# A change to a kernel

A Trainium2 kernel in raw Bass. Each change is traced through the code before it is run; then its result is given, and at the end why.

## The inputs

From the reference program:

~~~python
kernel_name = 'mk_conv_attn_hybrid_d2_conv_nchw512_r2_e72106'
~~~

The reference program's inputs, by name, type and shape:

~~~text
x: float32 [4, 256, 32, 32]
L0_conv_wq: float32 [32, 256]
L0_conv_bq: float32 [32]
L0_conv_wk: float32 [32, 256]
L0_conv_bk: float32 [32]
L0_conv_wv: float32 [256, 256]
L0_conv_bv: float32 [256]
L0_conv_gamma: float32 [1]
L1_attn_W1: float32 [256, 256]
L1_attn_W2: float32 [256, 256]
L1_attn_bias: float32 [256]
L1_ffn_expert_sel: float32 [32, 256]
L1_ffn_keys: float32 [32, 256, 64]
L1_ffn_values: float32 [32, 64, 256]
~~~

## The kernel

This version passes the check below. Parts that the changes do not touch are left out, as marked.

~~~python
import concourse.bass as bass
from concourse import mybir
from contextlib import ExitStack
F32 = mybir.dt.float32
F32R = mybir.dt.float32r
BF16 = mybir.dt.bfloat16
I32 = mybir.dt.int32
U32 = mybir.dt.uint32
ALU = mybir.AluOpType
ACT = mybir.ActivationFunctionType
AX = mybir.AxisListType
P = 128
B, C, H, W = 4, 256, 32, 32
HW = H * W
N = B * HW
TB = HW // P
NT = N // P
CH = C // P
QK = C // 8
# ... lines 20 to 25 stand in the diff
ID, WEIGHT, MEAN = C, C + 1, C + 2
HALF = P // 2
QUARTER = P // 4
SLOT_TILES = -(-(2 * N + NE * (QUARTER - 1)) // P)
MIN_FULL = (2 * N - NE * (P - 1)) // P
GROUP = 4
NB = 4
XB = 8
# ... lines 34 to 46 left out
DRAIN_WARM = 3
PLAN_WARM = 8
# ... lines 49 to 54 stand in the diff
END_COPY = 6
LAST_FULL = 4
Q_STEP, K_STEP = 2, 3
def attention_moe(nc, x_cm, x_key, x_tok, wqk4, bqk4, wvT, bv, gamma, w1, w2, bias, selT, keys, values, out):
    slots_d = nc.dram_tensor("slot_rows", [NE * CAP + P, ROW], F32, kind="Internal").ap()
    with ExitStack() as ctx:
        def sb(name, shape, dt=F32):
            return ctx.enter_context(nc.sbuf_tensor(name, shape, dt))
        def ps(name, shape, dt=F32):
            return ctx.enter_context(nc.psum_tensor(name, shape, dt))
        def sem(name):
            return ctx.enter_context(nc.semaphore(name))
        wqk = sb("wqk", [P, CH, 5 * QK])
        bqk = sb("bqk", [4 * QK, 2])
        wv = sb("wv", [P, CH, C])
        gbv = sb("gbv", [P, C])
# ... lines 71 to 77 stand in the diff
        ident = sb("ident", [P, P])
        band = sb("band", [P, 2 * P])
        band_r = sb("band_r", [P, 2 * P], F32R)
# ... lines 81 to 91 left out
        pad_rows = sb("pad_rows", [P, BLK, ROW])
        half_neg = sb("half_neg", [P, 1])
        xc_or_xin = sb("xc_or_xin", [P, max(2 * CH * HW, NB * GROUP * ROW)])
        xc = xc_or_xin[:, 0:2 * CH * HW].rearrange("p (b a n) -> p b a n", b=2, a=CH)
# ... lines 96 to 109 stand in the diff
        rstd1 = sb("rstd1", [P, 2, 3])
        u1 = sb("u1", [P, 2, C])
        uT_hi = sb("uT_hi", [P, 2, CH, P], F32R)
        uT_lo = sb("uT_lo", [P, 2, CH, P], F32R)
        z_hi = sb("z_hi", [P, 3, C], F32R)
# ... lines 115 to 124 stand in the diff
        u2T = sb("u2T", [P, 2, CH, P])
        ex = sb("ex", [P, 2, NE])
# ... lines 127 to 132 left out
        seen = sb("seen", [P, NE], BF16)
        spot = sb("spot", [P, 2, NE])
        picked = sb("picked", [P, 2, 2, NE])
        slot = sb("slot", [P, RB, 2], I32)
        full_i = sb("full_i", [P, NE], I32)
        lists = sb("lists", [P, 4, NE])
        rest = sb("rest", [P, NE])
        over_half = sb("over_half", [P, NE])
# ... lines 141 to 148 stand in the diff
        next_e = sb("next_e", [P, 4, NE])
        padr = sb("padr", [P, NE])
# ... lines 151 to 171 left out
        junk = t1.rearrange("p b n -> p (b n)")[:, 0:16 * NE].rearrange("p (n c e) -> p n c e", n=2, c=2)
        sched_i = u1[0:4, 0, 0:P].bitcast(I32)
# ... lines 174 to 180 stand in the diff
        uT = prob.rearrange("p b j v -> p b (j v)").rearrange("p b (k a n) -> p b k a n", k=GROUP, a=CH)
        kk = k_s.rearrange("p b g j v -> p b (g j v)")
        kk_two = kk[:, :, 0:GROUP * CH * HID].rearrange("p b (w a n) -> p b w a n", w=GROUP // 2, a=CH)
        kk_half = kk.rearrange("p b (k a n) -> p b k a n", k=GROUP, a=CH)
# ... lines 185 to 191 stand in the diff
        yb = vT[:, :, :, :].rearrange("p a (b k) n -> p (a b) k n", k=GROUP)
        X = ps("X", [P, 2048])
        bank = [X[:, i * 512:(i + 1) * 512] for i in range(4)] + [ps(f"bank{i}", [P, 512])[:, :] for i in range(4, 8)]
        E = X.rearrange("p (w c) -> p w c", w=WT)[:, :, 0:KB * W]
# ... lines 196 to 200 left out
        av_p = bank[7][:, 0:C]
        v_p = bank[7][:, C:2 * C]
        first_k_p, first_q_p = [bank[4], bank[5]], bank[6][:, 0:TB * H]
# ... lines 204 to 211 left out
        ld_wqk, ld_bqk, ld_first = sem("ld_wqk"), sem("ld_bqk"), [sem(f"ld_first{c}") for c in range(2)]
        ld_wv, ld_wmix, ld_bcast, ld_keys = sem("ld_wv"), sem("ld_wmix"), sem("ld_bcast"), sem("ld_keys")
        ld_xc = [sem(f"ld_xc{i}") for i in range(2)]
        ld_xk = sem("ld_xk")
        ld_xt = [sem(f"ld_xt{i}") for i in range(4)]
        pick_step, next_step, spare_done, warm_ready = sem("pick_step"), sem("next_step"), sem("spare_done"), sem("warm_ready")
        const_raw, const_done, gbv_done = sem("const_raw"), sem("const_done"), sem("gbv_done")
        k_spread = sem("k_spread")
        q_mm, k_mm, q_out, k_out, v_mm, v_out = sem("q_mm"), sem("k_mm"), sem("q_out"), sem("k_out"), sem("v_mm"), sem("v_out")
# ... lines 221 to 227 stand in the diff
        z_ended, end_clear = [sem(f"z_ended{i}") for i in range(2)], sem("end_clear")
        mv2_done, ve2_done, rstd2_done = sem("mv2_done"), sem("ve2_done"), sem("rstd2_done")
        u2_done, u2_copied, u2T_mm, u2T_out = sem("u2_done"), sem("u2_copied"), sem("u2T_mm"), sem("u2T_out")
        lg_mm, ex_done, ex1_done, sig_done = sem("lg_mm"), sem("ex_done"), sem("ex1_done"), sem("sig_done")
        top_done, topi_done, hot_done = sem("top_done"), sem("topi_done"), sem("hot_done")
        hotb_done, pos_mm, seen_done, spot_done = sem("hotb_done"), sem("pos_mm"), sem("seen_done"), sem("spot_done")
        picked_done, slot_done, cols_done = sem("picked_done"), sem("slot_done"), sem("cols_done")
        scattered = [sem(f"scattered{i}") for i in range(RB)]
        cnt_mm, plan, padr_done = sem("cnt_mm"), sem("plan"), sem("padr_done")
        sched_done, sched_mm, sched_out = sem("sched_done"), sem("sched_mm"), sem("sched_out")
        ld_rows = [sem(f"ld_rows{i}") for i in range(XB)]
        nmr1_done, nmr2_done, pads_done = sem("nmr1_done"), sem("nmr2_done"), sem("pads_done")
        mean_done, rebuilt = sem("mean_done"), sem("rebuilt")
        zeroed = sem("zeroed")
        cols_out, T_mm, T_out, H_mm, hid_out = sem("cols_out"), sem("T_mm"), sem("T_out"), sem("H_mm"), sem("hid_out")
        keys_out, values_out, Y_mm, y_out = sem("keys_out"), sem("values_out"), sem("Y_mm"), sem("y_out")
        y_sent = [sem(f"y_sent{i}") for i in range(NB)]
        stored = sem("stored")
        ld_tail, tail_added, tail_stored = [sem(f"ld_tail{r}") for r in range(2)], sem("tail_added"), sem("tail_stored")
        def after(eng, s, n):
            if n > 0:
                eng.wait_ge(s, n)
# ... lines 250 to 252 left out
        GROUPS = SLOT_TILES // GROUP
        NO_PAD_GROUPS = MIN_FULL // GROUP
        WHOLE_GROUPS = (2 * N - NE * (P - QUARTER)) // P // GROUP
        QUARTER_GROUPS = GROUPS - NE * QUARTER // P // GROUP
# ... lines 257 to 272 left out
        def entries(what, n):
            if parts(n) == 4:
                at = (n - QUARTER_GROUPS) * 4 * GROUP
                return sched_i[2 * what + 1:2 * what + 2, at:at + 4 * GROUP]
            at = n * 2 * GROUP
            return sched_i[2 * what:2 * what + 1, at:at + 2 * GROUP]
# ... lines 279 to 285 left out
            return quarter_keys(n, k, r // 2)[:, :, side_of(r)]
# ... lines 287 to 293 stand in the diff
        def end_copied(t):
# ... lines 295 to 300 stand in the diff
            return s - lag if 0 <= s - lag < NT else None
        def tiles(s, lag):
            if lag not in (S_MIX, S_NORM2, S_ROUTE):
                return [s - lag] if 0 <= s - lag < NT else []
            if s - lag == NT - 2:
                return [NT - 2, NT - 1]
            return [s - lag] if 0 <= s - lag < NT - 2 else []
# ... lines 308 to 313 left out
        def h_at(t):
            return hz_at(t)[:, 0:C]
# ... lines 316 to 319 left out
        def v_no(b, j):
            return b * KB + j
# ... lines 322 to 325 left out
        def _(sp):
# ... lines 327 to 331 left out
            sp.dma_start(bqk[:, :], bqk4).then_inc(ld_bqk, 16)
# ... lines 333 to 339 stand in the diff
            sp.dma_start(sels[:, :, :], selT.rearrange(half, p=P)).then_inc(ld_wmix, 16)
            def load_key_tokens(b):
                after(sp, k_mm, k_made(b - 1) if b > 1 else 0)
                sp.dma_start(xk[:, :, :], x_key[:, b * HW:(b + 1) * HW].rearrange(half, p=P)).then_inc(ld_xk, 16)
            load_key_tokens(1)
            def spread_k(b):
                sp.wait_ge(k_out, k_made(b))
                after(sp, e_mm, TB * (b - 1))
                for c in range(WT):
                    for g in range(WT):
                        sp.dma_start(k_s[c * QK:(c + 1) * QK, b % 2, g].rearrange("p j v -> p (j v)"),
                                     k_once[g * QK:(g + 1) * QK, :]).then_inc(k_spread, 16)
            def copy_end(t):
                sp.wait_ge(z_lo_done, t + 1)
                after(sp, h_mm, t)
                for part, z in enumerate((z_hi, z_lo)):
                    sp.dma_start(z_end[part * REACH:(part + 1) * REACH, t % 2, :].bitcast(F32),
                                 z[P - REACH:P, t % 3, :].bitcast(F32)).then_inc(z_ended[t % 2], 16)
# ... lines 358 to 420 left out
        def _(pool):
# ... lines 422 to 472 left out
            g.affine_select(out=band[:, :], in_=band[:, :], compare_op=ALU.is_ge, fill=0.0, base=REACH,
                            pattern=[[-1, 2 * P]], channel_multiplier=1).then_inc(const_done, 1)
            def layer_norm_factors(t, mv_t, rstd, used, ve_done, rstd_done, nmr_done):
# ... lines 476 to 479 left out
                g.tensor_scalar(rstd[:, t % 2, 2:3], mv_t[:, 0:1], rstd[:, t % 2, 1:2], -1.0 / C,
                                ALU.mult, ALU.mult).then_inc(nmr_done, 1)
            def scatter_rows(t, r):
# ... lines 483 to 494 stand in the diff
            def send(t):
# ... lines 496 to 505 stand in the diff
                layer_norm_factors(t, mv2[:, t % 2], rstd2, u2_copied, ve2_done, rstd2_done, nmr2_done)
# ... lines 507 to 519 stand in the diff
                                    ALU.subtract).then_inc(w_lo_done, 1)
            def first_row(t):
# ... lines 522 to 570 left out
            for i in range(NB):
                pool.wait_ge(y_sent[i], all_sent(i))
            sums_d = [out[r * N:r * N + IN_PLACE, :].rearrange("(c n k) e -> c n (k e)", c=SUMS, k=SUM_ROWS) for r in range(2)]
            for c in range(SUMS):
                g.dma_start(sums_d[0][c], sums_d[1][c], accum_op=ALU.add,
                            max_dma_last_dim=4 * SUM_ROWS * C).then_inc(stored, 16)
        @block.scalar
        def _(act):
            a = nc.scalar
            def q_evac(b, src):
                act.wait_ge(q_mm, b + 1)
                after(act, e_mm, TB * (b - 1))
# ... lines 583 to 588 stand in the diff
            a.activation(unused[:, :], warm[:, 0:1], ACT.Identity)
            act.wait_ge(ld_bqk, 16)
            q_evac(0, first_q_p)
# ... lines 592 to 598 stand in the diff
                after(act, ve_done, t)
                a.activation(squares[:, :], x, ACT.Square, bias=mv_t[:, 0:1], scale=-float(C),
                             accum_out=mv_t[:, 1:2]).then_inc(mv_done, 1)
                act.wait_ge(mv_done, t + 1)
# ... lines 603 to 611 stand in the diff
                a.activation(uT_hi[:, t % 2], uT_p, ACT.Copy).then_inc(uT_hi_done, 1)
            def z_high(t):
# ... lines 614 to 617 left out
                a.activation(z_hi[:, t % 3], z_at(t), ACT.Copy).then_inc(z_hi_done, 1)
            def second_turned(t):
                act.wait_ge(u2T_mm, t + 1)
                after(act, lg_mm, t - 1)
                a.activation(u2T[:, t % 2], u2T_at(t), ACT.Copy).then_inc(u2T_out, 1)
            def logits_exp(t):
                act.wait_ge(lg_mm, t + 1)
# ... lines 625 to 636 stand in the diff
                             scale=rstd2[:, t % 2, 1:2])
                a.activation(rows[:, t % RB, 0, MEAN:MEAN + 1], mv2[:, t % 2, 0:1], ACT.Copy, scale=1.0 / C).then_inc(mean_done, 1)
            def columns_written(t):
# ... lines 640 to 645 stand in the diff
                for t in tiles(s, S_ROUTE):
                    second_turned(t)
                for t in tiles(s, S_TURN):
                    first_norm(t)
                for t in tiles(s, S_ROUTE):
# ... lines 651 to 656 stand in the diff
                    second_squares(t)
                for t in tiles(s, S_ROUTE):
                    logits_exp(t)
                if s == 0:
                    act.wait_ge(ld_wmix, 48)
                    a.activation(w12_hi[:, :, :, :], w12_as, ACT.Copy).then_inc(w_hi_done, 1)
                    act.wait_ge(const_done, 1)
                    for side in range(2):
                        a.activation(band_end[side * REACH:(side + 1) * REACH, :], band[P - REACH:P, P:2 * P], ACT.Copy)
                    a.activation(band_r[:, :], band[:, :], ACT.Copy).then_inc(band_done, 1)
# ... lines 667 to 672 stand in the diff
                    second_norm(t)
                for t in tiles(s, S_MIX):
# ... lines 675 to 680 stand in the diff
            columns_written(NT - 6)
            second_copy(NT - 5)
# ... lines 683 to 727 left out
            def residual(n):
                after(act, y_sent[n % NB], sent_before(n))
                act.wait_ge(ld_rows[n % XB], rows_loaded(n))
                for k in range(GROUP):
                    done = a.activation(yb[:, n % NB, k, :], row_buffer(n)[:, k, 0:C], ACT.Identity,
                                        bias=row_buffer(n)[:, k, MEAN:MEAN + 1], scale=row_buffer(n)[:, k, MEAN + 1:MEAN + 2])
# ... lines 734 to 736 left out
            def load_last_tile(n):
                at = entry_of(n, GROUP - 1, 0)
# ... lines 739 to 747 left out
            def keys_copied(n):
# ... lines 749 to 751 left out
                for k in range(GROUP):
                    for r in range(parts(n)):
                        done = a.activation(keys_at(n, k, r), keys_s[:, :, bass.ds(expert[entry_of(n, k, r)], 1), :].rearrange(
# ... lines 755 to 787 left out
        def _(dve):
            v = nc.vector
            def first_k_evac(c):
                dve.wait_ge(k_mm, c + 1)
                v.tensor_scalar(k_s[:, 0, :, :, c * W // 2:(c + 1) * W // 2],
                                first_k_p[c].rearrange("p (v j g) -> p g j v", g=WT, j=KB),
                                bqk[:, 0:1], None, ALU.add).then_inc(k_out, 1)
            def v_evac(b, j):
                dve.wait_ge(v_mm, v_no(b, j) + 1)
                after(dve, av_mm, TB * (b - 1))
                src = first_v_p[j % len(first_v_p)] if b == 0 else v_at(b, j)
                v.scalar_tensor_tensor(out=vT[:, b % 2, j, :], in0=src, scalar=gam[:, 0:1], in1=gbv[:, :],
# ... lines 800 to 806 stand in the diff
            def z_low(t):
                dve.wait_ge(z_hi_done, t + 1)
                v.tensor_tensor(z_lo[:, t % 3], z_at(t), z_hi[:, t % 3].bitcast(F32), ALU.subtract).then_inc(z_lo_done, 1)
# ... lines 810 to 828 stand in the diff
                v.tensor_tensor(hot[:, t % 2], iota_e[:, 0:2, :], topi[:, t % 2, 0:2].unsqueeze(2).to_broadcast([P, 2, NE]),
                                ALU.is_equal).then_inc(hot_done, 1)
            def both_chosen(t):
                dve.wait_ge(hot_done, t + 1)
                after(dve, pos_mm, t - 1)
                v.tensor_tensor(hotb[:, t % 2], hot[:, t % 2, 0], hot[:, t % 2, 1], ALU.add).then_inc(hotb_done, 1)
            def place(t):
                dve.wait_ge(pos_mm, t + 1)
                v.tensor_tensor(spot[:, t % 2], pos_at(), ebase[:, :], ALU.add).then_inc(spot_done, 1)
                if t < NT - 1:
                    v.tensor_tensor(seen[:, :], seen[:, :], hotb[:, t % 2], ALU.add).then_inc(seen_done, 1)
            def entry_rows(t):
                dve.wait_ge(spot_done, t + 1)
                v.tensor_tensor(picked[:, t % 2], hot[:, t % 2],
                                spot[:, t % 2].unsqueeze(1).to_broadcast([P, 2, NE]), ALU.mult).then_inc(picked_done, 1)
            def rows_of_slots(t):
                dve.wait_ge(picked_done, t + 1)
                after(dve, scattered[t % RB], 32 * (t // RB))
                with nc.allow_low_precision(reason="a sum of whole numbers below 2**24, written as int32"):
                    v.tensor_reduce(slot[:, t % RB], picked[:, t % 2], AX.X, ALU.add).then_inc(slot_done, 1)
            for s in range(NT):
                work = proj_work(s - 1)
                if work and s > 1:
                    v_evac(work[0], work[1])
                for t in tiles(s, S_NORM2):
                    z_low(t)
                dve.wait_ge(e_mm, s + 1)
                v.tensor_reduce(gmax[:, s % 2].rearrange("p (w j) -> p w j", w=WT), E.rearrange("p w (j v) -> p w j v", v=W),
                                AX.X, ALU.max).then_inc(max_done, 1)
                dve.wait_ge(max_done, s + 1)
                after(dve, av_mm, s - 1)
                v.tensor_tensor(prob[:, s % 2].rearrange("p (j w) v -> p w j v", w=WT), E.rearrange("p w (j v) -> p w j v", v=W),
# ... lines 861 to 867 stand in the diff
                        v_evac(0, j)
                if s == 1:
                    v_evac(1, 0)
                for t in tiles(s, S_SEND):
                    place(t)
                for t in tiles(s, S_POS):
                    chosen(t)
                for t in tiles(s, S_SEND):
                    entry_rows(t)
                for t in tiles(s, S_POS):
                    both_chosen(t)
                for t in tiles(s, S_NORM2):
# ... lines 880 to 886 left out
                for t in tiles(s, S_ROUTE):
                    dve.wait_ge(ex_done, t + 1)
                    v.tensor_scalar(ex1[:, t % 2], ex[:, t % 2], 1.0, None, ALU.add).then_inc(ex1_done, 1)
                dve.wait_ge(sum_done, s + 1)
                after(dve, prob_done, s - 1)
                v.reciprocal(ginv[:, s % 2], gsum[:, s % 2]).then_inc(inv_done, 1)
                if s == 0:
                    for j in range(BEFORE_SUM, KB):
                        v_evac(0, j)
                    dve.wait_ge(const_done, 1)
                for t in tiles(s, S_AV):
                    first_sum(t)
                for t in tiles(s, S_ROUTE):
# ... lines 900 to 902 left out
                    after(dve, cols_done, t - 3)
                    v.max(top[:, t % 4], sig[:, t % 2]).then_inc(top_done, 1)
                    dve.wait_ge(top_done, t + 1)
                    v.max_index(topi[:, t % 2], top[:, t % 4], sig[:, t % 2]).then_inc(topi_done, 1)
            def place_rows(t):
                place(t)
                entry_rows(t)
                rows_of_slots(t)
            def plus_one(t):
                dve.wait_ge(ex_done, t + 1)
                v.tensor_scalar(ex1[:, t % 2], ex[:, t % 2], 1.0, None, ALU.add).then_inc(ex1_done, 1)
# ... lines 914 to 919 left out
                v.max(top[:, t % 4], sig[:, t % 2]).then_inc(top_done, 1)
# ... lines 921 to 941 stand in the diff
            z_low(NT - 2)
# ... lines 943 to 1139 left out
        def _(pe):
            m = nc.tensor
            def first_k_proj(c):
                for a in range(CH):
                    mm = m.matmul(first_k_p[c], wqk[:, a, 0:4 * QK], xc[:, 0, a, c * 512:(c + 1) * 512],
                                  start=(a == 0), stop=(a == CH - 1))
                mm.then_inc(k_mm, 1)
            def k_proj(b):
                pe.wait_ge(ld_xk, 16 * b)
                for a in range(CH):
                    tokens = xk[:, a, :].rearrange("p (g n) -> p g n", g=WT)
                    for g in range(WT):
                        mm = m.matmul(qk_p[g * QK:(g + 1) * QK, :], wqk[:, a, 0:QK], tokens[:, g],
                                      start=(a == 0), stop=(a == CH - 1))
                mm.then_inc(k_mm, 1)
            def q_proj(b, dst):
                for a in range(CH):
                    tokens = xc[:, b % 2, a, :].rearrange("p (t w h) -> p w t h", w=WT, h=H)
                    for c in range(WT):
                        mm = m.matmul(dst[c * QK:(c + 1) * QK, :], wqk[:, a, 4 * QK:5 * QK], tokens[:, c],
                                      start=(a == 0), stop=(a == CH - 1))
                mm.then_inc(q_mm, 1)
            def v_proj(b, j, dst):
                if b > 0 and j == 0:
                    pe.wait_ge(ld_xc[b % 2], xc_loads(b))
                terms = [(xc[:, b % 2, a, j * P:(j + 1) * P], wv[:, a, :]) for a in range(CH)]
                for i, (x, w) in enumerate(terms):
                    mm = m.matmul(dst, x, w, start=(i == 0), stop=(i == len(terms) - 1))
# ... lines 1168 to 1185 left out
            def energies(t):
# ... lines 1187 to 1194 left out
                for c in range(WT):
                    for g in range(WT):
                        at = slice(c * QK, (c + 1) * QK)
                        mm = m.matmul(E[g * H:(g + 1) * H, c, :], q_s[at, b % 2, tb, :],
# ... lines 1199 to 1222 left out
            def mix(t):
# ... lines 1224 to 1229 left out
                terms = [(u, w, a) for a in range(CH) for u, w in ((uT_hi, w12_hi), (uT_hi, w12_lo), (uT_lo, w12_hi))]
                for i, (u, w, a) in enumerate(terms):
                    mm = m.matmul(hz_at(t), u[:, t % 2, a, :], w[:, a].rearrange("p s n -> p (s n)"),
                                  start=(i == 0), stop=(i == len(terms) - 1))
                mm.then_inc(hz_mm, 1)
            def second_turn(t):
# ... lines 1236 to 1241 left out
                for a in range(CH):
                    mm = m.transpose(u2T_at(t)[:, a, :], rows[:, t % RB, 0, a * P:(a + 1) * P], ident[:, :])
                mm.then_inc(u2T_mm, 1)
            def memory(t):
                pe.wait_ge(z_lo_done, t + 1)
# ... lines 1247 to 1257 stand in the diff
            def logits(t):
                pe.wait_ge(u2T_out, t + 1)
                after(pe, ex_done, t)
                for a in range(CH):
                    mm = m.matmul(lg_p, u2T[:, t % 2, a, :], sels[:, a, :], start=(a == 0), stop=(a == CH - 1))
                mm.then_inc(lg_mm, 1)
            def attend(t):
                b = t // TB
                pe.wait_ge(prob_done, t + 1)
# ... lines 1267 to 1274 stand in the diff
                after(pe, uT_lo_done, t)
                for a in range(CH):
                    mm = m.transpose(uT_p[:, a, :], u1[:, t % 2, a * P:(a + 1) * P], ident[:, :])
                mm.then_inc(uT_mm, 1)
            for s in range(NT):
                if s > 2:
                    energies(s)
                if s == S_MIX:
                    pe.wait_ge(v_out, KB + 1)
                    for _ in range(FILL_WARM):
                        m.matmul(bank[4], warm[:, 0:P], warm[:, :], start=True, stop=True)
                for t in tiles(s, S_NORM2):
# ... lines 1287 to 1295 left out
                work = proj_work(s)
# ... lines 1297 to 1359 left out
            def transposes(n):
                pe.wait_ge(ld_rows[n % XB], rows_loaded(n))
                for q in range(2):
                    if n >= 1:
                        pe.wait_ge(T_out, 2 * (n - 1) + q + 1)
                    for k in (2 * q, 2 * q + 1):
                        for a in range(CH):
                            mm = m.transpose(T_p[q][:, k % 2, a, :], row_buffer(n)[:, k, a * P:(a + 1) * P], ident[:, :])
                    mm.then_inc(T_mm, 1)
            def hidden(n):
# ... lines 1370 to 1373 left out
                if parts(n) == 1:
                    for two in range(GROUP // 2):
                        pair = slice(2 * two, 2 * two + 2)
                        for a in range(CH):
                            mm = m.matmul(H_two[n % 2][:, two], kk_two[:, n % 2, two, a, :], uT[:, n % 2, pair, a, :],
                                          start=(a == 0), stop=(a == CH - 1))
                elif parts(n) == 2:
                    for k in range(GROUP):
                        for a in range(CH):
                            mm = m.matmul(H_half[n % 2][:, k], kk_half[:, n % 2, k, a, :], uT[:, n % 2, k, a, :],
                                          start=(a == 0), stop=(a == CH - 1))
                else:
                    for k in range(GROUP):
                        for two in range(2):
                            slots = slice(two * HALF, (two + 1) * HALF)
                            for a in range(CH):
                                mm = m.matmul(H_half[n % 2][:, k, slots], quarter_keys(n, k, two)[:, a, :], uT[:, n % 2, k, a, slots],
                                              start=(a == 0), stop=(a == CH - 1))
                mm.then_inc(H_mm, 1)
            def outputs(n):
# ... lines 1394 to 1399 left out
                if parts(n) == 4:
                    for k in range(GROUP):
                        for two in range(2):
                            slots = slice(two * HALF, (two + 1) * HALF)
                            mm = m.matmul(Y_p[n % 2][k % 2][slots, k // 2, :], hT_half[:, n % 2, k, slots],
# ... lines 1405 to 1429 left out
def kernel(**inputs):
# ... lines 1431 to 1453 left out
    args = [nc.dram_tensor(k, v.shape, mybir.dt.from_np(v.dtype), kind="ExternalInput").ap() for k, v in laid.items()]
    args.append(nc.dram_tensor("out", [2 * N, C], F32, kind="ExternalOutput").ap())
# ... lines 1456 to 1459 left out
~~~

## The check

Each version is built for the chip and then run in the instruction-level simulator with its race detector on. The run must end, and the outputs must be finite and agree with the reference within bounds. A version can fail by a data race, a semaphore race, a deadlock, NaN or inf, wrong values, a read of memory that it has not written, or a refusal by the build. The simulator fills memory that was never written with NaN and refuses most reads of bytes that still belong to an earlier tile.

## Change 1, to the kernel above

~~~diff
--- before.py
+++ after.py
@@ -20,6 +20,7 @@
 WT = P // H
 KB = W // WT
 REACH = 32
+BIAS_AT = (2 * REACH, 3 * REACH)
 NE, HID = 32, 64
 CAP = N + P
 ROW = C + 4
@@ -49,6 +50,7 @@
 FIRST_WARM = 9
 WARM = 14
 PADROW = 2 * N
+SPLIT = KB // 2
 S_AV, S_TURN, S_MIX, S_NORM2, S_ROUTE, S_POS, S_SEND = 1, 2, 3, 4, 5, 6, 7
 LAST = S_SEND
 RB = 5
@@ -71,7 +73,7 @@
         gam = sb("gam", [P, 1])
         w12_hi = sb("w12_hi", [P, CH, 2, C], F32R)
         w12_lo = sb("w12_lo", [P, CH, 2, C], F32R)
-        biasb = sb("biasb", [P, C])
+        bias_rows = sb("bias_rows", [P, C], F32R)
         sels = sb("sels", [P, CH, NE])
         keys_s = sb("keys_s", [P, CH, NE, HID])
         values_s = sb("values_s", [P, NE, C])
@@ -96,14 +98,14 @@
         q_s = sb("q_s", [P, 2, TB, H])
         k_s = sb("k_s", [P, 2, WT, KB, W])
         k_once = sb("k_once", [P, KB * W])
+        bias_s = k_once
         vT = sb("vT", [P, 2, KB, C])
         xt = sb("xt", [P, 4, C])
         prob = sb("prob", [P, 2, KB * WT, W])
         gmax = sb("gmax", [P, 2, WT * KB])
         gsum = sb("gsum", [P, 2, WT * KB])
         ginv = sb("ginv", [P, 2, WT * KB])
-        t1 = sb("t1", [P, 3, C])
-        t1b = sb("t1b", [P, 3, C])
+        t1 = sb("t1", [P, 4, C])
         squares = sb("squares", [P, C])
         eps_col = sb("eps_col", [P, 1])
         mv1 = sb("mv1", [P, 2, 2])
@@ -115,10 +117,14 @@
         z_lo = sb("z_lo", [P, 3, C], F32R)
         z_end = sb("z_end", [P, 2, C], F32R)
         band_end = sb("band_end", [P, P], F32R)
-        t2 = sb("t2", [P, NT, C])
-        w12 = t2[:, NT - 2 * CH:].rearrange("p (s a) n -> p s a n", s=2)
-        xk = t2[:, NT - 2 * CH - TB:NT - 2 * CH].rearrange("p (a k) n -> p a (k n)", a=CH)
-        w12_as = t2[:, NT - 2 * CH:].rearrange("p (s a) n -> p a s n", s=2)
+        with nc.sbuf_tensor("p_hi", [P, SPLIT * P], F32R) as p_hi, nc.sbuf_tensor("p_lo", [P, SPLIT * P], F32R) as p_lo, \
+                nc.sbuf_tensor("v_hi", [P, 2, SPLIT, C], F32R) as v_hi, nc.sbuf_tensor("v_lo", [P, 2, SPLIT, C], F32R) as v_lo:
+            pass
+        t2_room = sb("t2_room", [P, NT, C])
+        t2 = t2_room[:, NT - 4:]
+        w12 = t2[:, :].rearrange("p (s a) n -> p s a n", s=2)
+        xk = t2_room[:, NT - 4 - TB:NT - 4].rearrange("p (a k) n -> p a (k n)", a=CH)
+        w12_as = t2[:, :].rearrange("p (s a) n -> p a s n", s=2)
         mv2 = sb("mv2", [P, 2, 2])
         rstd2 = sb("rstd2", [P, 2, 3])
         rows = sb("rows", [P, RB, 2, ROW])
@@ -141,8 +147,7 @@
         twice_rest = sb("twice_rest", [P, NE])
         quarters_i = sb("quarters_i", [P, NE], I32)
         tiles_i = sb("tiles_i", [P, NE], I32)
-        plan_f = t1b.rearrange("p b n -> p (b n)")
-        drow = plan_f[:, 0:4 * NE]
+        drow = t1.rearrange("p b n -> p (b n)")[:, 16 * NE:20 * NE]
         plan_x = xt.rearrange("p b n -> p (b n)")
         tincl, texcl = (plan_x[:, (24 + 4 * i) * NE:(28 + 4 * i) * NE] for i in range(2))
         rowt = sb("rowt", [P, 4 * NE + 1])
@@ -174,7 +179,7 @@
         xin = xc_or_xin[:, 0:NB * GROUP * ROW].rearrange("p (b k r) -> p b k r", b=NB, k=GROUP)
         far = 2 * GROUP * P // C
         QV = far - (-(XB - NB) * GROUP * ROW // C)
-        xin_far = t2[:, far:].rearrange("p t n -> p (t n)")[:, 0:(XB - NB) * GROUP * ROW].rearrange(
+        xin_far = t2_room[:, far:].rearrange("p t n -> p (t n)")[:, 0:(XB - NB) * GROUP * ROW].rearrange(
             "p (b k r) -> p b k r", b=XB - NB, k=GROUP)
         dest = sb("dest", [P, 2 * NB, GROUP], I32)
         wgt = sb("wgt", [P, 2 * NB, GROUP])
@@ -185,7 +190,7 @@
         hT = q_s.rearrange("p b t h -> p (b t h)").rearrange("p (b k n) -> p b k n", b=2, k=GROUP // 2)
         vv = rows.rearrange("p t r n -> p (t r n)")[:, 0:4 * GROUP * C // 2].rearrange(
             "p (b k r n) -> p b k r n", b=2, k=GROUP // 2, r=2)
-        hT_half = t2[:, 0:2 * GROUP * P // C].rearrange("p t n -> p (t n)").rearrange("p (b k n) -> p b k n", b=2, k=GROUP)
+        hT_half = t2_room[:, 0:2 * GROUP * P // C].rearrange("p t n -> p (t n)").rearrange("p (b k n) -> p b k n", b=2, k=GROUP)
         vv_half = vv.rearrange("p b k r n -> p (b k r) n").rearrange("p (b k) n -> p b k n", k=GROUP)
         pads_as_keys = pad_rows.rearrange("p k r -> p (k r)")[:, 0:2 * GROUP * C].rearrange("p (t k a n) -> p t k a n", t=2, k=GROUP, a=CH)
         tail = xc_or_xin[:, 0:2 * TAIL_ROWS * C].rearrange("p (r n) -> p r n", r=2)
@@ -221,7 +226,9 @@
         e_mm, max_done, centred, exp_done = sem("e_mm"), sem("max_done"), sem("centred"), sem("exp_done")
         sum_done, inv_done, prob_done, av_mm = sem("sum_done"), sem("inv_done"), sem("prob_done"), sem("av_mm")
         t1_done, mv1_done, ve1_done = sem("t1_done"), sem("mv1_done"), sem("ve1_done")
-        rstd1_done, u1_done, t1b_done = sem("rstd1_done"), sem("u1_done"), sem("t1b_done")
+        rstd1_done, u1_done = sem("rstd1_done"), sem("u1_done")
+        half_scaled, p_hi_done, p_lo_done = sem("half_scaled"), sem("p_hi_done"), sem("p_lo_done")
+        v_hi_done, v_lo_done, ld_bias, bias_hi_done, bias_done = sem("v_hi_done"), sem("v_lo_done"), sem("ld_bias"), sem("bias_hi_done"), sem("bias_done")
         w_hi_done, w_lo_done, uT_hi_done = sem("w_hi_done"), sem("w_lo_done"), sem("uT_hi_done")
         uT_mm, uT_lo_done, hz_mm, h_mm, t2_done = sem("uT_mm"), sem("uT_lo_done"), sem("hz_mm"), sem("h_mm"), sem("t2_done")
         band_done, z_hi_done, z_lo_done = sem("band_done"), sem("z_hi_done"), sem("z_lo_done")
@@ -287,7 +294,7 @@
         def quarter_keys(n, k, two):
             return pads_as_keys[:, two, k] if n == QUARTER_GROUPS else kk_half[:, two, k]
         def quarter_values(n, k, two):
-            return t2[:, QV + two * GROUP + k, :] if n == QUARTER_GROUPS else vv_half[:, two, k, :]
+            return t2_room[:, QV + two * GROUP + k, :] if n == QUARTER_GROUPS else vv_half[:, two, k, :]
         def proj_work(s):
             b, j = s // TB + 1, s % TB
             return (b, j) if s >= 0 and b < B else None
@@ -295,6 +302,14 @@
             return 0 <= t < NT - LAST_FULL and t % TB < TB - 1
         def ends_copied(t):
             return len([n for n in range(t % 2, t + 1, 2) if end_copied(n)])
+        def in_parts(t):
+            return t >= TB
+        def parts_made(t):
+            return t + 1 - TB
+        def v_parts(b, j):
+            return (b - 1) * SPLIT + j + 1
+        def prob_as(t):
+            return prob[:, t % 2, 0:SPLIT * WT].rearrange("p j v -> p (j v)")
         def k_made(b):
             return 2 + b
         def tile(s, lag):
@@ -333,7 +348,8 @@
             sp.dma_start(wv[:, :, :], wvT.rearrange(half, p=P)).then_inc(ld_wv, 16)
             sp.dma_start(gbv[:, :], bv.to_broadcast([P, C])).then_inc(ld_bcast, 16)
             sp.dma_start(gam[:, :], gamma.to_broadcast([P, 1])).then_inc(ld_bcast, 16)
-            sp.dma_start(biasb[:, :], bias.to_broadcast([P, C])).then_inc(ld_bcast, 16)
+            for at in BIAS_AT:
+                sp.dma_start(bias_s[at:at + 1, :], bias).then_inc(ld_bias, 16)
             sp.dma_start(xc[:, 1, :, :], x_cm[:, HW:2 * HW].rearrange(half, p=P)).then_inc(ld_xc[1], 16)
             sp.dma_start(w12[:, 0], w1.rearrange(half, p=P)).then_inc(ld_wmix, 16)
             sp.dma_start(w12[:, 1], w2.rearrange(half, p=P)).then_inc(ld_wmix, 16)
@@ -483,12 +499,6 @@
                 g.indirect_dma_start(
                     out=slots_d, out_offset=bass.IndirectOffsetOnAxis(ap=slot[:, t % RB, r:r + 1], axis=0),
                     in_=rows[:, t % RB, r, :], in_offset=None).then_inc(scattered[t % RB], 16)
-            def add_bias(t):
-                if t == 0:
-                    pool.wait_ge(ld_bcast, 48)
-                pool.wait_ge(t1_done, t + 1)
-                after(pool, t2_done, t - 2)
-                g.tensor_tensor(t1b[:, t % 3], t1[:, t % 3], biasb[:, :], ALU.add).then_inc(t1b_done, 1)
             def rows_complete(t):
                 pool.wait_ge(slot_done, t + 1)
                 pool.wait_ge(cols_done, t + 1)
@@ -496,10 +506,26 @@
                 rows_complete(t)
                 scatter_rows(t, 0)
                 scatter_rows(t, 1)
+            def scale_blocks(t, low, high, done):
+                at = slice(low * WT, high * WT)
+                g.tensor_tensor(prob[:, t % 2, at], prob[:, t % 2, at],
+                                ginv[:, t % 2, at].unsqueeze(2).to_broadcast([P, (high - low) * WT, W]),
+                                ALU.mult).then_inc(done, 1)
             def scale_by_sums(t):
                 pool.wait_ge(inv_done, t + 1)
-                g.tensor_tensor(prob[:, t % 2], prob[:, t % 2],
-                                ginv[:, t % 2].unsqueeze(2).to_broadcast([P, WT * KB, W]), ALU.mult).then_inc(prob_done, 1)
+                if not in_parts(t):
+                    scale_blocks(t, 0, KB, prob_done)
+                else:
+                    scale_blocks(t, 0, SPLIT, half_scaled)
+                    scale_blocks(t, SPLIT, KB, prob_done)
+                    pool.wait_ge(half_scaled, parts_made(t))
+                    pool.wait_ge(p_hi_done, parts_made(t))
+                    after(pool, av_mm, t)
+                    g.tensor_tensor(p_lo[:, :], prob_as(t), p_hi[:, :].bitcast(F32), ALU.subtract).then_inc(p_lo_done, 1)
+            def value_low(b, j):
+                pool.wait_ge(v_hi_done, v_parts(b, j))
+                g.tensor_tensor(v_lo[:, b % 2, j, :], vT[:, b % 2, j, :], v_hi[:, b % 2, j, :].bitcast(F32),
+                                ALU.subtract).then_inc(v_lo_done, 1)
             def first_factors(t):
                 layer_norm_factors(t, mv1[:, t % 2], rstd1, u1_done, ve1_done, rstd1_done, nmr1_done)
             def second_factors(t):
@@ -507,13 +533,21 @@
             for s in range(NT):
                 for t in tiles(s, S_TURN):
                     first_factors(t)
-                for t in tiles(s, S_MIX):
-                    add_bias(t)
                 for t in tiles(s, S_SEND + 1):
                     send(t)
+                work = proj_work(s - 1)
+                if work and work[1] < SPLIT:
+                    value_low(work[0], work[1])
                 for t in tiles(s, S_NORM2):
                     second_factors(t)
                 scale_by_sums(s)
+                if s == Q_STEP:
+                    pool.wait_ge(bias_hi_done, 4)
+                    low = slice(BIAS_AT[1], BIAS_AT[1] + 1)
+                    for i in range(2):
+                        g.tensor_tensor(z_end[low, i, :], bias_s[low, :], bias_rows[low, :].bitcast(F32), ALU.subtract).then_inc(bias_done, 1)
+                    pool.wait_ge(bias_done, 2)
+                    g.tensor_tensor(bias_rows[low, :], bias_s[low, :], bias_rows[low, :].bitcast(F32), ALU.subtract).then_inc(bias_done, 1)
                 if s == 0:
                     pool.wait_ge(w_hi_done, 1)
                     g.tensor_tensor(w12_lo[:, :, :, :], w12_as, w12_hi[:, :, :, :].bitcast(F32),
@@ -583,6 +617,7 @@
                 a.activation(q_s[:, b % 2].rearrange("p t h -> p (t h)"), src, ACT.Identity, bias=bqk[:, 1:2]).then_inc(q_out, 1)
             def k_evac(b):
                 act.wait_ge(k_mm, k_made(b))
+                act.wait_ge(bias_done, 3)
                 after(act, k_spread, 16 * WT * WT * (b - 1))
                 a.activation(k_once[:, :], qk_p, ACT.Identity, bias=bqk[:, 0:1]).then_inc(k_out, 1)
             act.wait_ge(warm_ready, 1)
@@ -592,7 +627,7 @@
             def first_norm(t):
                 act.wait_ge(nmr1_done, t + 1)
                 after(act, uT_mm, t - 1)
-                a.activation(u1[:, t % 2], t1[:, t % 3], ACT.Identity, bias=rstd1[:, t % 2, 2:3],
+                a.activation(u1[:, t % 2], t1[:, t % 4], ACT.Identity, bias=rstd1[:, t % 2, 2:3],
                              scale=rstd1[:, t % 2, 1:2]).then_inc(u1_done, 1)
             def squared(x, mv_t, rstd_t, t, x_done, rstd_done, mv_done, ve_done):
                 act.wait_ge(x_done, t + 1)
@@ -603,9 +638,9 @@
                 after(act, rstd_done, t - 1)
                 a.activation(rstd_t[:, 0:1], mv_t[:, 1:2], ACT.Identity, bias=eps_col[:, 0:1], scale=1.0 / C ** 3).then_inc(ve_done, 1)
             def first_squares(t):
-                squared(t1[:, t % 3], mv1[:, t % 2], rstd1[:, t % 2], t, t1_done, rstd1_done, mv1_done, ve1_done)
+                squared(t1[:, t % 4], mv1[:, t % 2], rstd1[:, t % 2], t, t1_done, rstd1_done, mv1_done, ve1_done)
             def second_squares(t):
-                squared(t2[:, t], mv2[:, t % 2], rstd2[:, t % 2], t, t2_done, rstd2_done, mv2_done, ve2_done)
+                squared(t2[:, t % 4], mv2[:, t % 2], rstd2[:, t % 2], t, t2_done, rstd2_done, mv2_done, ve2_done)
             def turned(t):
                 act.wait_ge(uT_mm, t + 1)
                 after(act, hz_mm, t - 1)
@@ -625,12 +660,12 @@
                 after(act, ex1_done, t - 1)
                 a.activation(ex[:, t % 2], lg_p, ACT.Exp, scale=-1.0).then_inc(ex_done, 1)
             def second_copy(t):
-                a.activation(rows[:, t % RB, 1, 0:C], t2[:, t], ACT.Identity, bias=rstd2[:, t % 2, 2:3],
+                a.activation(rows[:, t % RB, 1, 0:C], t2[:, t % 4], ACT.Identity, bias=rstd2[:, t % 2, 2:3],
                              scale=rstd2[:, t % 2, 1:2]).then_inc(u2_copied, 1)
             def second_norm(t):
                 act.wait_ge(nmr2_done, t + 1)
                 after(act, scattered[t % RB], 32 * (t // RB))
-                a.activation(rows[:, t % RB, 0, 0:C], t2[:, t], ACT.Identity, bias=rstd2[:, t % 2, 2:3],
+                a.activation(rows[:, t % RB, 0, 0:C], t2[:, t % 4], ACT.Identity, bias=rstd2[:, t % 2, 2:3],
                              scale=rstd2[:, t % 2, 1:2]).then_inc(u2_done, 1)
             def second_factors_kept(t):
                 a.activation(rows[:, t % RB, 0, MEAN + 1:MEAN + 2], rstd2[:, t % 2, 0:1], ACT.Copy,
@@ -640,6 +675,20 @@
                 a.activation(rows[:, t % RB, :, ID], out_ids[:, t, :], ACT.Copy)
                 act.wait_ge(top_done, t + 1)
                 a.activation(rows[:, t % RB, :, WEIGHT], top[:, t % 4, 0:2], ACT.Copy).then_inc(cols_done, 1)
+            def bias_high():
+                act.wait_ge(end_clear, 3)
+                act.wait_ge(ld_bias, 32)
+                high, low = (slice(at, at + 1) for at in BIAS_AT)
+                for rows_of_bias, source in ((bias_rows[low, :], bias_s[low, :]), (bias_rows[high, :], bias_s[high, :]),
+                                             (z_end[high, 0, :], bias_s[high, :]), (z_end[high, 1, :], bias_s[high, :])):
+                    a.activation(rows_of_bias, source, ACT.Copy).then_inc(bias_hi_done, 1)
+            def prob_high(t):
+                act.wait_ge(half_scaled, parts_made(t))
+                after(act, av_mm, t)
+                a.activation(p_hi[:, :], prob_as(t), ACT.Copy).then_inc(p_hi_done, 1)
+            def value_high(b, j):
+                act.wait_ge(v_out, v_no(b, j) + 1)
+                a.activation(v_hi[:, b % 2, j, :], vT[:, b % 2, j, :], ACT.Copy).then_inc(v_hi_done, 1)
             for s in range(NT):
                 for t in tiles(s, S_MIX):
                     turned(t)
@@ -651,6 +700,9 @@
                     second_copy(t)
                 act.wait_ge(centred, s + 1)
                 a.activation(prob[:, s % 2], prob[:, s % 2], ACT.Exp).then_inc(exp_done, 1)
+                work = proj_work(s - 1)
+                if work and work[1] < SPLIT:
+                    value_high(work[0], work[1])
                 for t in tiles(s, S_POS):
                     columns_written(t)
                 for t in tiles(s, S_NORM2):
@@ -667,6 +719,8 @@
                 work = proj_work(s)
                 if work and work[1] == Q_STEP:
                     q_evac(work[0], qk_p)
+                    if s == Q_STEP:
+                        bias_high()
                 elif work and work[1] == K_STEP:
                     k_evac(work[0])
                 for t in tiles(s, S_NORM2):
@@ -675,6 +729,8 @@
                     z_high(t)
                 for t in tiles(s, S_NORM2):
                     second_factors_kept(t)
+                if in_parts(s):
+                    prob_high(s)
                 for t in tiles(s, S_AV):
                     first_squares(t)
             turned(NT - 3)
@@ -800,7 +856,11 @@
                                        op0=ALU.mult, op1=ALU.add).then_inc(v_out, 1)
             v.memset(warm[:, :], 0.0).then_inc(warm_ready, 1)
             v.memset(z_end[2 * REACH:P, :, :].bitcast(F32), 0.0)
+            v.memset(bias_rows[:, :].bitcast(F32), 0.0)
             v.memset(band_end[2 * REACH:P, :].bitcast(F32), 0.0).then_inc(end_clear, 1)
+            dve.wait_ge(end_clear, 1)
+            for at in BIAS_AT:
+                v.memset(band_end[at:at + 1, :].bitcast(F32), 1.0).then_inc(end_clear, 1)
             dve.wait_ge(ld_bqk, 16)
             for c in range(2):
                 first_k_evac(c)
@@ -810,19 +870,18 @@
             def first_sum(t):
                 dve.wait_ge(av_mm, t + 1)
                 dve.wait_ge(ld_xt[t % 4], 16 * (t // 4 + 1))
-                after(dve, t1b_done, t - 2)
+                after(dve, t2_done, t - 3)
                 after(dve, u1_done, t - 2)
                 after(dve, nmr1_done, t - 1)
-                v.scalar_tensor_tensor(out=t1[:, t % 3], in0=av_p, scalar=1.0, in1=xt[:, t % 4], op0=ALU.mult, op1=ALU.add,
+                v.scalar_tensor_tensor(out=t1[:, t % 4], in0=av_p, scalar=1.0, in1=xt[:, t % 4], op0=ALU.mult, op1=ALU.add,
                                        accum_out=mv1[:, t % 2, 0:1]).then_inc(t1_done, 1)
             def turned_low(t):
                 dve.wait_ge(uT_hi_done, t + 1)
                 v.tensor_tensor(uT_lo[:, t % 2], uT_p, uT_hi[:, t % 2].bitcast(F32), ALU.subtract).then_inc(uT_lo_done, 1)
             def second_sum(t):
                 dve.wait_ge(h_mm, t + 1)
-                dve.wait_ge(t1b_done, t + 1)
                 after(dve, mean_done, t - 1)
-                v.scalar_tensor_tensor(out=t2[:, t], in0=h_at(t), scalar=1.0, in1=t1b[:, t % 3], op0=ALU.mult, op1=ALU.add,
+                v.scalar_tensor_tensor(out=t2[:, t % 4], in0=h_at(t), scalar=1.0, in1=t1[:, t % 4], op0=ALU.mult, op1=ALU.add,
                                        accum_out=mv2[:, t % 2, 0:1]).then_inc(t2_done, 1)
             def chosen(t):
                 dve.wait_ge(topi_done, t + 1)
@@ -861,7 +920,7 @@
                                 gmax[:, s % 2].rearrange("p (w j) -> p w j", w=WT).unsqueeze(3)
                                 .to_broadcast([P, WT, KB, W]), ALU.subtract).then_inc(centred, 1)
                 if s == 0:
-                    dve.wait_ge(ld_bcast, 48)
+                    dve.wait_ge(ld_bcast, 32)
                     v.tensor_scalar(gbv[:, :], gbv[:, :], gam[:, 0:1], None, ALU.mult).then_inc(gbv_done, 1)
                     dve.wait_ge(gbv_done, 1)
                     for j in range(BEFORE_SUM):
@@ -921,21 +980,13 @@
             def best_places(t):
                 dve.wait_ge(top_done, t + 1)
                 v.max_index(topi[:, t % 2], top[:, t % 4], sig[:, t % 2]).then_inc(topi_done, 1)
-            def last_bias(t):
-                dve.wait_ge(t1b_done, NT - S_MIX)
-                dve.wait_ge(t1_done, t + 1)
-                after(dve, t2_done, t - 2)
-                v.tensor_tensor(t1b[:, t % 3], t1[:, t % 3], biasb[:, :], ALU.add).then_inc(t1b_done, 1)
             z_low(NT - 4)
             turned_low(NT - 3)
             place_rows(NT - 7)
             chosen(NT - 6)
             both_chosen(NT - 6)
-            last_bias(NT - 3)
-            last_bias(NT - 2)
             first_sum(NT - 1)
             second_sum(NT - 4)
-            last_bias(NT - 1)
             place_rows(NT - 6)
             turned_low(NT - 2)
             z_low(NT - 3)
@@ -1247,11 +1298,14 @@
                 pe.wait_ge(band_done, 1)
                 terms = [(band_r[:, 0:P], z[:, t % 3, :]) for z in (z_hi, z_lo)]
                 if end_copied(t - 1):
-                    pe.wait_ge(end_clear, 1)
+                    pe.wait_ge(bias_done, 3)
                     pe.wait_ge(z_ended[(t - 1) % 2], 32 * ends_copied(t - 1))
                     terms.append((band_end[:, :], z_end[:, (t - 1) % 2, :]))
-                elif t % TB > 0:
-                    terms += [(band_r[:, P:2 * P], z[:, (t - 1) % 3, :]) for z in (z_hi, z_lo)]
+                else:
+                    pe.wait_ge(bias_done, 3)
+                    terms.append((band_end[:, :], bias_rows[:, :]))
+                    if t % TB > 0:
+                        terms += [(band_r[:, P:2 * P], z[:, (t - 1) % 3, :]) for z in (z_hi, z_lo)]
                 for i, (b_, z) in enumerate(terms):
                     mm = m.matmul(h_at(t), b_, z, start=False, stop=(i == len(terms) - 1), skip_group_check=True)
                 mm.then_inc(h_mm, 1)
@@ -1267,8 +1321,17 @@
                 pe.wait_ge(v_out, min(t + 1 + TB, B * KB) if t > 0 else KB)
                 after(pe, t1_done, t)
                 pr = prob[:, t % 2].rearrange("p (j w) v -> p j (w v)", w=WT)
-                for j in range(KB):
-                    mm = m.matmul(av_p, pr[:, j, :], vT[:, b % 2, j, :], start=(j == 0), stop=(j == KB - 1))
+                in_float = range(SPLIT, KB) if in_parts(t) else range(KB)
+                for j in in_float:
+                    mm = m.matmul(av_p, pr[:, j, :], vT[:, b % 2, j, :], start=(j == in_float[0]),
+                                  stop=(j == KB - 1 and not in_parts(t)))
+                if in_parts(t):
+                    pe.wait_ge(v_lo_done, v_parts(b, SPLIT - 1))
+                    pe.wait_ge(p_lo_done, parts_made(t))
+                    for j in range(SPLIT):
+                        at = slice(j * P, (j + 1) * P)
+                        for p_, v_ in ((p_hi, v_hi), (p_hi, v_lo), (p_lo, v_hi)):
+                            mm = m.matmul(av_p, p_[:, at], v_[:, b % 2, j, :], start=False, stop=(j == SPLIT - 1 and p_ is p_lo))
                 mm.then_inc(av_mm, 1)
             def turn(t):
                 pe.wait_ge(u1_done, t + 1)
~~~

### Trace

1. Hunks in order.
- `BIAS_AT` = (64, 96); `SPLIT` = KB // 2 = 4, with WT = 4, KB = 8, TB = 8, NT = 32.
- `biasb` becomes `bias_rows` [128, 256] F32R. `bias_s` aliases `k_once` [128, 256]. `t1b` goes, `t1` grows to 4 slots.
- `p_hi`, `p_lo`, `v_hi`, `v_lo` are allocated in a `with` block that closes at once; `t2_room` [128, 32, 256] is allocated next. `t2` is rows 28..31, also viewed as `w12`/`w12_as`; `xk` is rows 20..27.
- `drow` moves into `t1`; `xin_far`, `hT_half`, `quarter_values` use `t2_room`.
- New semaphores `half_scaled`, `p_hi_done`, `p_lo_done`, `v_hi_done`, `v_lo_done`, `ld_bias`, `bias_hi_done`, `bias_done`; `t1b_done` goes.
- SP: two bias DMAs into partitions 64 and 96 of `bias_s`.
- Pool: `add_bias` removed; split scaling, `p_lo`, `value_low`, low bias at `s == Q_STEP`.
- ACT: `k_evac` waits `bias_done`; `% 4` indices; `bias_high`, `prob_high`, `value_high`.
- DVE: memsets of `bias_rows` and ones in `band_end`; waits of `first_sum` and `second_sum`; `ld_bcast` 32; `last_bias` removed.
- PE: bias term in `memory`; split products in `attend`.

2. Does the overlay collide with `t2_room`? Sizes per partition: `p_hi` and `p_lo` 4·128·4 = 2048 bytes each, `v_hi` and `v_lo` 2·4·256·4 = 8192 each, total 20480 bytes = 20 rows of 1024 bytes. If `t2_room` starts where the freed tensors started, they cover rows 0..19, and `xk` starts at row 32 − 4 − 8 = 20. The ranges are disjoint. The later users `hT_half` (rows 0..3) and `xin_far` belong to the expert phase; their waits are left out. The four tensors are used after their block has closed, and the Trainium skill does not say how the builder treats that, so this stays an open risk. Space falls: `t1b` frees 3 KiB, `t1` takes 1 KiB.

3. Are the `z_end` rows ordered? DVE clears partitions 64..127 with a memset that carries no increment, then `bias_rows`, then `band_end` with `end_clear` + 1. ACT `bias_high` waits `end_clear` ≥ 3 (1 + 2 ones-rows) and `ld_bias` ≥ 32 (2 × 16, the full count). The Trainium skill, PSUM — Partial Sum Buffer, gives the VectorE queue as strict FIFO with engine-attached increments firing on completion, and the increments come from later instructions of that queue. Pool waits `bias_hi_done` ≥ 4, writes `z_end[96]` twice, waits `bias_done` ≥ 2, then rewrites `bias_rows[96]` in place, giving 3. `copy_end` writes partitions 0..63 only, so the bias rows survive.

4. Is the bias added once per tile? Rows 64 and 96 of `band_end` are ones. With `end_copied(t - 1)` the product with `z_end` adds hi (row 64) plus lo (row 96). Otherwise `bias_rows` has zeros in rows 0..63, which cancel the band part, and hi and lo in rows 64 and 96. For t = 0, 8 and 31 the else branch applies; for t = 1 the first. Start partitions 64 and 96 are quadrant starts, and both Pool inputs start at 96.

5. Is `k_once` overwritten early? `k_evac(1)` runs at s = 3 and waits `bias_done` ≥ 3, after the last read of `bias_s`. Pool at s = 2 waits on `bias_high`, which ACT issues at its s = 2 after `q_evac(1)`; ACT instructions before it need Pool work of s ≤ 2 that precedes that wait. No cycle forms.

6. Counts of the split. `value_high(1, 0)` at ACT s = 1 waits `v_out` ≥ 9: eight `v_evac(0, j)` and `v_evac(1, 0)`. `v_parts(1, 3)` = 4, `v_parts(3, 3)` = 12, equal to 3 batches × 4. `parts_made(8)` = 1, `parts_made(31)` = 24. `prob_high(8)` waits `half_scaled` ≥ 1 and `av_mm` ≥ 8, so `attend(7)` is done; `attend(8)` waits `p_lo_done` ≥ 1, which follows `p_hi_done`. `v_hi[:, 1]` is rewritten for b = 3 after `v_evac(3, j)`, which waits `av_mm` ≥ 16, past every read of batch 1. `attend(t - 1)` needs `t1_done` ≥ t − 1 from DVE step t − 1, which does not depend on ACT step t. The group opens with `start` at j = 4 and closes on the last `p_lo` term.

7. Reuse of `t1[:, t % 4]`. `first_sum(4)` overwrites slot 0. It waits `t2_done` ≥ 1, covering the read by `second_sum(0)`, and `u1_done` ≥ 2, covering `first_norm(0)`. At t = 31 the wait is `t2_done` ≥ 28, met by `second_sum(27)` at s = 31. `second_sum(t)` lost its `t1b_done` wait, but `h_mm` ≥ t + 1 descends from `u1_done` and so from `t1_done`.

8. `t2[:, t % 4]` against `w12`. `second_sum(0)` now writes row 28 at s = 4, the bytes that `w12_hi` and `w12_lo` read at s = 0. It waits `h_mm` ≥ 1, which follows `mix(0)`, a reader of `w12_lo`; the waits of `mix` are left out.

9. Reuse of `t2[:, t % 4]`, which is new: each tile had its own row before. Readers on ACT are `second_squares(t)` and `second_norm(t)` at s = t + 4, and `second_copy(t)` at s = t + 5, in the second S_ROUTE loop. `second_sum(4)` overwrites slot 0 with waits `h_mm` ≥ 5 and `mean_done` ≥ 3. The third `mean_done` comes from `second_factors_kept(2)` at ACT s = 6. `second_copy(0)` was issued at ACT s = 5, earlier on the same FIFO queue, with many waited increments between. In general `mean_done` ≥ t − 1 comes from step t + 2 and the last read of tile t − 4 sits at step t + 1. For the tail, the visible `second_copy(NT - 5)` reads slot 27 % 4 = 3, which `second_sum(31)` overwrites after `mean_done` ≥ 30, from tile 29. That factor follows `second_squares(29)` and lies later in the ACT tail than lines 681 and 682, though the rest of the tail is left out.

10. Removed waits. `add_bias` held `ld_bcast` ≥ 48; the semaphore now reaches 32 from `gbv` and `gam`, and the DVE wait is 32. Its `t1_done` and `t2_done` waits guarded only `t1b`. `memory` lost `end_clear` ≥ 1; `bias_done` ≥ 3 descends from `end_clear` ≥ 3.

11. `drow` takes elements 512..639 of `t1`, beside `junk` at 0..511, so the two are disjoint. They lie in slots 0 to 2; slot 2 holds tile 30, read by `second_sum(30)` on DVE, and the plan code that writes `drow` is left out.

12. Operand legality. F32R outputs from ACT Copy and Pool subtract, with `.bitcast(F32)` on inputs, keep 4-byte elements and no Pool operand lies in PSUM. One accumulation group mixes F32 and F32R matmuls into `av_p`, all over 128 partitions and 256 columns of bank 7.

13. Weighing. No printed line shows a fault that is certain. The possible ones rank: a build refusal or stale-tile complaint over tensors used after their block closed, then an unordered access in the unseen tail. The riskiest new access that can be traced is the overwrite of `t2[:, t % 4]`, closed by `after(dve, mean_done, t - 1)`. The forecast is a pass.

Verdict before the run: it passes the check (chance of passing: 62 in 100).

### Result

The version failed with a data race.

~~~text
RaceCondition: Serialization hazard (Pool instruction with Q7 core 6 reading SBUF partitions 96-111 then Pool instruction with Q7 core 0 reading SBUF partitions 96-111): the earlier instruction is Pool instruction #50 and engine Pool is only synchronized with Pool instructions through #48 when the current instruction issues; two Q7 cores both reading, or both writing, the same 16 SBUF partitions at the same time can corrupt data and hang the Pool engine (seen on trn2 hardware). Make the Pool engine wait for the earlier instruction's completion before it issues the current one.
Earlier instruction:
I-1090 :  PL TensorTensor wait:S[inv_done]>=3 out=[dt.float32@prob_set:[[2048, 128], [1, 1024]]] in=[dt.float32@prob_set:[[2048, 128], [1, 1024]], dt.float32@ginv_set:[[64, 128], [1, 32], [0, 32]]] op=AluOpType.mult  update:S[prob_done]++1
Current instruction:
I-1092 :  PL TensorTensor wait:S[bias_hi_done]>=4 out=[dt.float32r@z_end_set+49152:[[512, 1], [1, 256]]] in=[dt.float32@k_once_set+24576:[[256, 1], [1, 256]], dt.float32@bias_rows_set+24576:[[256, 1], [1, 256]]] op=AluOpType.subtract  update:S[bias_done]++1
~~~

## Trying a fix

The message pairs I-1090, the `prob_done` multiply of tile 2 on 128 partitions, with I-1092, the first one-row subtract into `z_end[low, i, :]`. In I-1090 partitions 96-111 belong to core 6; an operand that starts at partition 96 is served by core 0. `scale_by_sums(2)` is Pool instruction #50, Pool knows its own work only through #48, and `bias_hi_done` says nothing of #50. The added block at `s == Q_STEP` set this off. The mirror slip follows it: the last subtract into `bias_rows[low, :]` runs on core 0, and `first_factors(1)` at step 3 waits on ACT work issued before `k_evac(1)`, the waiter for `bias_done` 3. One repair is to bound the block on both sides, by `prob_done` before and `bias_done` after; starting at 96 is needed by the matmul rows.

~~~diff
--- before.py
+++ after.py
@@ -543,4 +543,5 @@
                 scale_by_sums(s)
                 if s == Q_STEP:
+                    pool.wait_ge(prob_done, s + 1)
                     pool.wait_ge(bias_hi_done, 4)
                     low = slice(BIAS_AT[1], BIAS_AT[1] + 1)
@@ -549,4 +550,5 @@
                     pool.wait_ge(bias_done, 2)
                     g.tensor_tensor(bias_rows[low, :], bias_s[low, :], bias_rows[low, :].bitcast(F32), ALU.subtract).then_inc(bias_done, 1)
+                    pool.wait_ge(bias_done, 3)
                 if s == 0:
                     pool.wait_ge(w_hi_done, 1)
~~~

At `s` = 2 `prob_done` reaches 3 with I-1090, so core 6 has finished before core 0 starts on partition 96. The wait for `bias_done` 3 holds step 3 until the last subtract has ended. Both waits count increments of Pool instructions already issued, so no new cycle can form, and no space changes. The remaining risk is a second fault that the first hid, in the reuse of `t2_room` or `t1` by the left-out expert phase; a pass is more likely. Chance of passing: 77 in 100.

The patched version passed the check.

The run confirms that both waits together clear the message; the patched version was not run on a chip. It cures the fault and gives up only the overlap of the bias block with its Pool neighbours. The closing wait was never tested alone, and its reason rests in part on left-out waits of `layer_norm_factors`. "starting at 96 is needed" overstates: `BIAS_AT` chooses that row. Rows 0 to 63 of `z_end` hold the copied ends, so in this layout the bias rows cannot start at partition 0.

## Why change 1 failed

The deciding rule comes from the message: two Q7 cores must not both read, or both write, the same 16 partitions at once, even in different tensors. Before the change the printed Pool compute instructions spanned all 128 partitions, so one core alone served each group of 16 and they needed no wait on each other for this rule. The message reports corruption and hangs on trn2.

The trace in hindsight. Step 3 traced the new Pool subtractions by their data waits only and never looked at the Pool neighbour `scale_by_sums(s)`, printed directly above. Step 4 closed with "both Pool inputs start at 96", which is true but treated a quadrant start as enough; it never asked which Q7 core serves a one-partition operand. Step 12 checked Pool only for PSUM and element size.

The visible sign was `slice(BIAS_AT[1], BIAS_AT[1] + 1)`: a printed Pool compute operand that does not start at partition 0, issued behind a 128-partition instruction. The Trainium skill, GPSIMD Engine Reference, warns that consecutive Pool instructions are no barrier between cores; its example is a read after another core's write, and the message applies the same lack of order to two reads.

The counts of step 6 hold on recount. Step 13 was wrong to say that no printed line shows a certain fault, to name the overwrite of `t2[:, t % 4]` as the riskiest traceable access and to forecast a pass: the printed Pool lines held the fault. The risks it named, tensors used after their block closed and `t2[:, t % 4]`, stand unchanged in the patched version, which passed.

To carry over. When a change adds a Pool compute instruction on a partition slice that does not start at 0, check that completion waits separate it from the full-width Pool instructions before and after it, even when they touch other tensors.
